# A change to a kernel

A Trainium2 kernel in raw Bass. Each change is traced through the code before it is run; then its result is given, and at the end why.

## The inputs

From the reference program:

~~~python
kernel_name = 'mk_early_fusion_d1_tok_img1024_r4_a8685e'
~~~

The reference program's inputs, by name, type and shape:

~~~text
x: float32 [8, 256, 64, 2]
txt: float32 [8, 512, 256]
L0_tok_log_dt: float32 [256]
L0_tok_inv_A_real: float32 [256, 64]
L0_tok_A_imag: float32 [256, 64]
L0_tok_B_ri: float32 [256, 64, 2]
L0_attn_Wq: float32 [256, 1024]
L0_attn_Wk: float32 [256, 256]
L0_attn_Wv: float32 [256, 256]
L0_attn_Wo: float32 [1024, 256]
L0_ffn_Wr: float32 [256, 8]
L0_ffn_br: float32 [8]
L0_ffn_W1: float32 [8, 256, 512]
L0_ffn_b1: float32 [8, 512]
L0_ffn_W2: float32 [8, 512, 256]
L0_ffn_b2: float32 [8, 256]
~~~

## The kernel

This version passes the check below. Parts that the changes do not touch are left out, as marked.

~~~python
import math
from contextlib import ExitStack
import numpy as np
import concourse.bass as bass
from concourse import mybir
P = 128
NB, SEQ, D = 8, 768, 256
IMG, TXT = 256, 512
NS = 64
HEADS, KV, DH = 16, 4, 64
GH = HEADS // KV
TT = SEQ // P
IT = IMG // P
KC = D // P
TOK = NB * SEQ
NE, FF, TOPK = 8, 512, 2
FC = FF // P
EPS = 1e-5
LOADED = (5 * KC + 2) * 16
NIT = NB * KV
STRIDE = TOK + P
# ... lines 22 to 27 stand in the diff
I32 = mybir.dt.int32
U32 = mybir.dt.uint32
ALU = mybir.AluOpType
ACT = mybir.ActivationFunctionType
AX = mybir.AxisListType
def hold(eng, sem, value):
    eng.wait_ge(sem, value)
    eng.nop(nofuse=True)
class Tally:
    def __init__(self, eng, sem, base=0):
        self.eng, self.sem, self.base, self.n = eng, sem, base, 0
# ... lines 39 to 42 left out
    def link(self, ins):
        self.eng.wait_ge(self.sem, self.base + self.mark(ins))
def token_rows(img_d, c):
    return img_d[c].rearrange("r d -> (r d)").rearrange("(q x b) -> x q b", x=16, b=64)
def normalise_rows(v, k, x, ln, tiles):
    st, mv, ve, y, y2 = ln
    some = slice(tiles[0], tiles[-1] + 1)
    for t in tiles:
        k.mark(v.bn_stats(st[:, t, :], x[:, t, :]))
    v.wait_ge(k.sem, k.base + k.n)
    for t in tiles:
        k.mark(v.bn_aggr(mv[:, t, :], st[:, t, :]))
    v.wait_ge(k.sem, k.base + k.n)
    k.link(v.tensor_scalar(ve[:, some], mv[:, some, 1], EPS, None, ALU.add))
# ... lines 57 to 63 left out
    for t in tiles:
        last = v.tensor_scalar(x[:, t, :], x[:, t, :], mv[:, t, 0:1], y[:, t:t + 1], ALU.subtract, ALU.mult)
    return last
def vandermonde(nc, sem, io, ident, img_d, wq, wk, wv, wr, br, loaded, x0, ln, x_in, text_ready):
    AN, BN = 4, 64
    GM = NB * AN
    HH = IMG // P
# ... lines 71 to 74 left out
    with ExitStack() as ctx:
        def sb(name, shape, dt=F32):
            return ctx.enter_context(nc.sbuf_tensor(name, shape, dt))
        wre, wim = sb("wre", [P, P, BN + 1]), sb("wim", [P, P, BN + 1])
        kt = sb("kt", [P, HH * 32, BN])
# ... lines 80 to 94 left out
        sq = kt[:].rearrange("p q b -> p (q b)").rearrange("p (r x) -> p r x", r=2)
        def square(r, n):
            return sq[:, r, 0:P * n].rearrange("p (h n) -> p h n", n=n)
        ps = ctx.enter_context(nc.psum_tensor("ps_v", [P, 8, 512], F32))
# ... lines 99 to 105 left out
        with nc.Block() as block:
            @block.sync
            def _(sp):
                sp.dma_start(logdt[:], io["log_dt"].rearrange("(a p) -> p a", p=P), allow_slow_non_contiguous=True).then_inc(loaded_a, 16)
                sp.dma_start(inva[:], io["inv_A_real"].rearrange("(a p) n -> p a n", p=P)).then_inc(loaded_a, 16)
                sp.dma_start(aim[:], io["A_imag"].rearrange("(a p) n -> p a n", p=P)).then_inc(loaded_a, 16)
                sp.dma_start(bri[:], io["B_ri"].rearrange("(a p) n r -> p a n r", p=P)).then_inc(loaded_a, 16)
                for c in range(NB):
                    sp.dma_start(cnat[:, c], io["x"][c].rearrange("(a p) n r -> p a n r", p=P)).then_inc(loaded_c, 16)
                for c in range(KC):
                    rows = slice(P * c, P * c + P)
                    sp.dma_start(wv[:, c], io["Wv"][rows]).then_inc(loaded, 16)
                    for h in range(2):
                        half = slice(DH // 2 * h, DH // 2 * (h + 1))
                        for w, name in ((wk, "Wk"), (wq, "Wq")):
                            sp.dma_start(w[:, c, h].rearrange("p (x d) -> p x d", d=DH // 2),
                                         io[name][rows].rearrange("p (x d) -> p x d", d=DH)[:, :, half]).then_inc(loaded, 16)
                sp.dma_start(wr[:], io["Wr"].rearrange("(k p) n -> p k n", p=P)).then_inc(loaded, 16)
                sp.dma_start(br[:], io["br"].unsqueeze(0).to_broadcast([P, NE])).then_inc(loaded, 16)
                sp.dma_start(x0[:, IT:TT, :], io["txt"][0].rearrange("(t p) d -> p t d", p=P)).then_inc(x_in, 16)
                for q in range(4):
                    sp.wait_ge(bank_out, 2 * (q + 1))
                    for n in (q, q + 4):
                        sp.dma_start(token_rows(img_d, 0)[:, 8 * n:8 * n + 8, :], kt[0:P:NB, 8 * n:8 * n + 8, :]).then_inc(stored, 16)
                sp.wait_ge(stored, 16 * 8)
                sp.wait_ge(loaded, LOADED)
            @block.gpsimd
            def _(pool):
                pool.memset(ident[:], 0.0).then_inc(id_ready, 1)
# ... lines 135 to 138 left out
            def _(act):
# ... lines 140 to 150 left out
                for q in range(4):
                    act.wait_ge(bank_full, q + 1)
                    for n in (q, q + 4):
                        act.activation(kt[:, 8 * n:8 * n + 8, :], ps[:, n].rearrange("p (q b) -> p q b", b=BN), ACT.Copy).then_inc(bank_out, 1)
            @block.tensor
            def _(pe):
                pe.wait_ge(id_ready, 2)
                pe.wait_ge(loaded_c, 16 * NB)
                for q in range(4):
                    for k in range(4):
                        c, r = (4 * q + k) // 2, k % 2
                        last = pe.transpose(ps[:, 1 + q, P * k:P * k + P], cnat[:, c].rearrange("p a n r -> p (a n) r")[:, :, r], ident[:])
                    last.then_inc(tr_c, 1)
                pe.wait_ge(nat_ready, 1)
                b2v = b2[:].rearrange("p a n r -> p (a n) r")
                for k, src in enumerate((zre[:], zim[:], b2v[:, :, 0], b2v[:, :, 1])):
                    last = pe.transpose(ps[:, 0, P * k:P * k + P], src, ident[:])
                last.then_inc(tr_z, 1)
                pe.wait_ge(ct_ready, 4)
                for q in range(4):
                    pe.wait_ge(g_ready, q + 1)
                    for k in range(8):
                        for j in range(4):
                            h = 4 * (8 * q + k) + j
                            for n, (g, w) in enumerate(((gre, wre), (gim, wim))):
                                for half in range(2):
                                    lo = NS * half
                                    last = pe.matmul(ps[GM * j:GM * j + GM, 4 * half + q, BN * k:BN * k + BN],
                                                     g[lo:lo + NS, h].rearrange("p a c -> p (a c)"),
                                                     w[lo:lo + NS, h, 0:BN], start=(n == 0), stop=(n == 1))
                    last.then_inc(bank_full, 1)
            @block.vector
            def _(v):
# ... lines 184 to 189 left out
                link(v.tensor_scalar(kf, tk, MAGIC, None, ALU.subtract))
# ... lines 191 to 223 left out
                def cmul(ore, oim, ar, ai, br, bi):
                    n = ore.shape[2]
                    t1, t2, t3, t4 = (tm[k][:, 0:P * n].rearrange("p (h n) -> p h n", n=n) for k in range(4))
                    mark(v.tensor_tensor(t1, ar, br, ALU.mult))
                    mark(v.tensor_tensor(t2, ai, bi, ALU.mult))
                    mark(v.tensor_tensor(t3, ar, bi, ALU.mult))
                    link(v.tensor_tensor(t4, ai, br, ALU.mult))
                    mark(v.tensor_tensor(ore, t1, t2, ALU.subtract))
# ... lines 232 to 238 left out
                for stage, k in enumerate(SQUARE):
# ... lines 240 to 245 left out
                    link(v.tensor_tensor(wre[:, :, even], square(0, k // 2), square(1, k // 2), ALU.subtract))
# ... lines 247 to 253 left out
                for q in range(4):
# ... lines 255 to 258 left out
                    br, bi = (b[:, heads].unsqueeze(3).to_broadcast(shape) for b in (bare, baim))
                    mark(v.tensor_tensor(t1, br, cr, ALU.mult))
                    mark(v.tensor_tensor(t2, bi, ci, ALU.mult))
                    mark(v.tensor_tensor(t3, br, ci, ALU.mult))
                    link(v.tensor_tensor(t4, bi, cr, ALU.mult))
                    mark(v.tensor_tensor(gre[:, heads], t1, t2, ALU.add))
                    v.tensor_tensor(gim[:, heads], t4, t3, ALU.subtract).then_inc(g_ready, 1)
                    v.wait_ge(g_ready, q + 1)
                v.wait_ge(x_in, 16)
                normalise_rows(v, Tally(v, text_dve), x0, ln, range(IT, TT)).then_inc(text_ready, 1)
    return kt
def load_rows(eng, oT, oT_d, oT_in, b, q):
    oT_b = oT_d.rearrange("(b g) p h s -> b p g h s", g=KV)[b]
    for half in range(2):
# ... lines 273 to 279 stand in the diff
    NQ, NJ = P // QD, SEQ // QD
    HALFSTEPS = STEPS // 2
    RING = 4
    HH = DH // 2
    TURN = [(0, 0), (0, 1), (1, 0), (1, 1)]
    Q_JOBS = [("q", c, h) for c, h in TURN]
    K_JOBS = [("k", c, h) for c, h in TURN]
# ... lines 287 to 300 left out
    LINKS = 6
    NORMS = 2 * TT + 15
    Q_MOVES, K_MOVES, V_MOVES, V_STORES = 4, 4, NQ, NQ
    with ExitStack() as ctx:
        def sb(name, shape, dt=F32):
            return ctx.enter_context(nc.sbuf_tensor(name, shape, dt))
        table = sb("a_table", [P, 2, SEQ])
        st, mv, ve, y, y2 = ln
        xT = sb("a_xT", [P, KC, SEQ])
# ... lines 310 to 319 stand in the diff
        prob = sb("a_prob", [P, RING, SEQ])
        o = sb("a_o", [P, 2, TT, NQ, QD])
        inv_d = nc.dram_tensor("inv_d", (QD, NQ, QD), F32, kind="Internal").ap()
        q_d = nc.dram_tensor("q_d", (P, 2, SEQ), F32, kind="Internal").ap()
        v_d = nc.dram_tensor("v_d", (2, KV, QD, NQ, TT, DH), F32, kind="Internal").ap()
        S = ctx.enter_context(nc.psum_tensor("ps_s", [P, 2, 2, 512], F32))
        O = ctx.enter_context(nc.psum_tensor("ps_o", [P, NQ, 512], F32))
        table_in, norm_dve, norm_ready = sem("a_table_in"), sem("a_norm_dve"), sem("a_norm_ready")
# ... lines 328 to 387 left out
        def rotate(eng, job, c, number, scratch, made, free):
            done, base = part[job], number * LINKS
# ... lines 390 to 396 left out
            eng.wait_ge(done, base + 4)
            for f in free:
                eng.wait_ge(*f)
            eng.tensor_tensor(out[:, 0, tok], scratch[0], scratch[1], ALU.subtract).then_inc(done, 1)
            eng.tensor_tensor(out[:, 1, tok], scratch[2], scratch[3], ALU.add).then_inc(done, 1)
            eng.wait_ge(done, base + LINKS)
        def stats(eng, n, at):
            k = Tally(eng, norm_dve, n * NORMS)
# ... lines 405 to 411 left out
            if at == 0:
                eng.wait_ge(x_in, n * 32 + 32)
# ... lines 414 to 418 left out
            elif at == 2:
                eng.wait_ge(norm_dve, k.base + k.n)
                for t in range(TT):
                    k.mark(eng.bn_aggr(mv[:, t, :], st[:, t, :]))
                eng.wait_ge(norm_dve, k.base + k.n)
# ... lines 424 to 426 left out
            elif at == 3:
                eng.wait_ge(norm_dve, k.base + k.n)
# ... lines 429 to 431 left out
        with nc.Block() as block:
            @block.sync
            def _(sp):
                def load(b):
                    sp.dma_start(x[:, 0:IT, :], img_d[b].rearrange("(t p) d -> p t d", p=P)).then_inc(x_in, 16)
                    sp.dma_start(x[:, IT:TT, :], io["txt"][b].rearrange("(t p) d -> p t d", p=P)).then_inc(x_in, 16)
                def move_k(par, g):
                    for r in range(2):
                        for h in range(2):
                            at = DH * r + HH * h
# ... lines 442 to 447 left out
                def load_q(par, i):
                    hold(sp, q_stored, i * 16)
                    for r in range(2):
                        for h in range(2):
                            at = DH * r + HH * h
                            sp.dma_start(qT[at:at + HH, par], q_d[:, h, :].rearrange("(j p) s -> p j s", p=HH)).then_inc(q_in[par], 16)
                def store_v(b):
                    hold(sp, x_out, v_made(b))
                    pause(sp, v_in, (b - 1) * (KV * V_MOVES * 16))
                    for n in range(NQ):
                        sp.dma_start(v_d[b % 2, :, :, n].rearrange("g r t d -> r g t d"), vraw[QD * n:QD * n + QD]).then_inc(v_stored, 16)
                def move_v(b, g):
                    pause(sp, pv_done, (b * KV + g) * NJ)
                    hold(sp, v_stored, b * (V_STORES * 16) + V_STORES * 16)
                    for q in range(NQ):
                        sp.dma_start(vrep[QD * q:QD * q + QD], v_d[b % 2, g]).then_inc(v_in, 16)
                def move_inv(i):
                    hold(sp, inv_ready, i + 1)
                    for q in range(NQ):
                        sp.dma_start(inv_d[:, q, :], invT[QD * q:QD * q + QD, :]).then_inc(inv_stored, 16)
                    hold(sp, inv_stored, i * (16 * NQ) + 16 * NQ)
                    pause(sp, o_done, i)
                    for c in range(2):
                        sp.dma_start(invrow[DH * c:DH * c + DH].rearrange("p h t q s -> p (h t q s)"),
                                     inv_d[HALFSTEPS * c:HALFSTEPS * c + HALFSTEPS].rearrange("n q s -> (n q s)").unsqueeze(0).to_broadcast([DH, HALFSTEPS * P])).then_inc(inv_in, 16)
                def store(i):
                    hold(sp, o_done, i + 1)
                    sp.dma_start(oT_d[i], o[:].rearrange("p h t q s -> p h (t q s)")).then_inc(o_stored, 16)
                def iteration(b, g):
                    i = b * KV + g
                    if first_it(i):
                        hold(sp, x_done, IMAGE_AT + 1)
                        hold(sp, rows_stored, (NB - 1) * 16)
                        load(1)
                    if g == KV - 2 and b + 2 < NB:
                        hold(sp, x_done, job_no(b, 1, len(JOBS[1])))
                        load(b + 2)
# ... lines 485 to 502 left out
                    if not first_it(i):
                        store(i - 1)
                def next_stage():
                    hold(sp, x_out, job_no(NB, 0, 0))
                    hold(sp, part["q"], NIT * (2 * LINKS))
                    hold(sp, part["k"], NB * (2 * LINKS))
                    for par in range(2):
                        hold(sp, k_in[par], NB * 2 * (K_MOVES * 16))
                    hold(sp, q_stored, (NIT - 1) * 16)
# ... lines 512 to 517 stand in the diff
                    store(NIT - 1)
                    hold(sp, o_stored, NIT * 16)
                sp.dma_start(x[:, 0:IT, :], img_d[0].rearrange("(t p) d -> p t d", p=P)).then_inc(x_in, 16)
                sp.dma_start(table[:], io["rotary"]).then_inc(table_in, 16)
                for c in range(1, NB):
                    sp.dma_start(token_rows(img_d, c), kt[c:P:NB]).then_inc(rows_stored, 16)
                for r in (1, 0):
                    hold(sp, part["k"], (2 - r) * LINKS)
                    for h in range(2):
                        at = DH * r + HH * h
                        sp.dma_start(kT[at:at + HH, 0, :], kp[0:HH, h, HALF * r:HALF * r + HALF]).then_inc(k_in[0], 16)
                hold(sp, part["q"], 2 * LINKS)
                for j in (0, 2, 1, 3):
                    for r in range(2):
                        for h in range(2):
                            at = DH * r + HH * h
                            sp.dma_start(qT[at:at + HH, 0, j, :], qp[HH * j:HH * j + HH, h, :]).then_inc(q_first[j], 16)
                loop(sp, iteration, drain)
            @block.tensor
            def _(pe):
                def project(X, job, c, h, xn, g):
                    if job == "text":
                        for m in range(TT - IT):
                            last = pe.transpose(X[:, P * m:P * m + P], x[:, IT + m, P * c:P * c + P], ident[:])
                    elif job == "image":
                        for m in range(4):
                            last = pe.transpose(X[:, P * m:P * m + P], x[:, m % IT, P * (m // IT):P * (m // IT) + P], ident[:])
                    elif job == "n":
                        for m in range(4):
                            k, t = (4 * c + m) // TT, (4 * c + m) % TT
                            last = pe.transpose(X[:, P * m:P * m + P], x[:, t, P * k:P * k + P], ident[:])
                    elif job == "v":
                        for t in range(2):
                            tok = slice(P * (2 * c + t), P * (2 * c + t) + P)
                            for k in range(KC):
                                last = pe.matmul(X[:, KV * DH * t:KV * DH * (t + 1)], xn[:, k, tok], wv[:, k, :], start=(k == 0), stop=(k == KC - 1))
                    else:
                        for k in range(KC):
                            w = wq[:, k, h, P * g:P * g + P] if job == "q" else wk[:, k, h, :]
                            last = pe.matmul(X[:, 0:HALF], w, xn[:, k, HALF * c:HALF * c + HALF], start=(k == 0), stop=(k == KC - 1))
                    last.then_inc(x_done, 1)
                def scores(b, g, s):
# ... lines 560 to 567 left out
                    for r in range(2):
                        rows = slice(DH * r, DH * r + DH)
                        last = pe.matmul(S[:, s % 2, r, 0:HALF], qT[rows, par, 2 * hp + c, P * t:P * t + P], kT[rows, par, :], start=True, stop=True)
                    last.then_inc(scores_ready, 1)
                def values(par, j):
                    for c in range(2):
                        for q in range(NQ):
                            rows = slice(QD * q, QD * q + QD)
                            last = pe.matmul(O[DH * c:DH * c + DH, q, 0:HALF], vrep[rows, j % NQ, j // NQ, :], keys(par, c, j, rows),
                                             start=(j == 0), stop=(j == NJ - 1))
                    last.then_inc(pv_done, 1)
# ... lines 579 to 586 left out
                def iteration(b, g):
                    i = b * KV + g
                    for s in range(STEPS):
# ... lines 590 to 592 left out
                        for bb, gg, n, (job, c, h) in jobs_at(b, g, s):
                            if n < NQ and (bb or gg):
                                pe.wait_ge(o_out, (bb * KV + gg) * NQ + (n + 1 - NQ))
                            pe.wait_ge(x_out, job_no(bb, gg, n - NQ + 1))
                            if (job, c) == ("n", 0):
                                pe.wait_ge(norm_ready, bb + 2)
                            project(O[:, n % NQ], job, c, h, xT, (gg + 2) % KV)
                def drain():
                    for n in range(NJ // GROUP):
                        group(NB - 1, KV, n)
                pe.wait_ge(text_ready, 1)
                pe.wait_ge(loaded, LOADED)
                for n, (job, c, h) in enumerate(FIRST):
                    if n == IMAGE_AT:
                        pe.wait_ge(norm_ready, 1)
                    wait(pe, x_out, n if n in (2, IMAGE_AT + 1) else n - NQ + 1)
# ... lines 609 to 614 stand in the diff
                    act.wait_ge(x_done, n + 1)
                    if free:
                        act.wait_ge(*free)
                    if job == "text":
                        out = act.activation(xT[:, c, IT * P:SEQ], X, ACT.Copy)
                    elif job == "image":
                        out = act.activation(xT[:, :, 0:IT * P], X.rearrange("p (k s) -> p k s", k=KC), ACT.Copy)
                    elif job == "n":
                        out = act.activation(xT[:].rearrange("p c s -> p (c s)")[:, 4 * P * c:4 * P * (c + 1)], X, ACT.Copy)
                    elif job == "v":
                        out = act.activation(vraw[:, :, 2 * c:2 * c + 2, :].rearrange("p g t d -> p t g d"), X.rearrange("p (t g d) -> p t g d", t=2, g=KV), ACT.Copy)
                    elif job == "q":
                        out = act.activation(raw[:, c, h, :], X[:, 0:HALF], ACT.Copy, scale=DH ** -0.5)
# ... lines 628 to 630 left out
                def exps(i, par, s):
                    act.wait_ge(max_ready, i * STEPS + s + 1)
                    wait(act, t_ready, i * STEPS + s - RING + 1)
                    act.activation(prob[:, s % RING, :].rearrange("p (r k) -> p r k", r=2), S[:, s % 2, :, 0:HALF], ACT.Exp,
# ... lines 635 to 641 left out
                def copies(b, g, s):
                    for bb, gg, n, (job, c, h) in jobs_at(b, g, s):
# ... lines 644 to 650 left out
                        evacuate(O[:, n % NQ], job_no(bb, gg, n), job, c, h, free)
# ... lines 652 to 665 left out
                def drain():
                    exps(NIT - 1, 1, STEPS - 1)
                    for q in range(NQ):
                        copy_o(NIT - 1, q)
                for n, (job, c, h) in enumerate(FIRST):
                    free = (part["q"], (2 - c) * LINKS) if n >= FIRST_AT["q1"] and h == 0 else None
                    evacuate(O[:, n % NQ], n, job, c, h, free)
                loop(act, iteration, drain)
            @block.gpsimd
            def _(pool):
                scratch = [prod[:, n, :] for n in range(4)]
                def normalise(n):
                    for at in range(3, 6):
                        stats(pool, n, at)
                    hold(pool, norm_dve, n * NORMS + NORMS)
                    for t in range(TT):
                        last = pool.tensor_scalar(x[:, t, :], x[:, t, :], mv[:, t, 0:1], y[:, t:t + 1], ALU.subtract, ALU.mult)
                    last.then_inc(norm_ready, 1)
                def scale_o(i):
                    pool.wait_ge(o_out, i * NQ + NQ)
# ... lines 686 to 703 left out
            @block.vector
            def _(v):
                def maxima(i, s):
                    v.wait_ge(scores_ready, i * STEPS + s + 1)
                    v.tensor_reduce(nmax[:, s % RING:s % RING + 1], S[:, s % 2, :, 0:HALF], AX.XY, ALU.max, negate=True).then_inc(max_ready, 1)
# ... lines 709 to 713 left out
                def invert(i, par):
                    wait(v, inv_stored, i * (16 * NQ))
# ... lines 716 to 736 left out
                v.wait_ge(x_in, 32)
                k = Tally(v, norm_dve)
                normalise_rows(v, k, x, ln, range(IT)).then_inc(norm_ready, 1)
                v.nop().then_inc(norm_dve, NORMS - k.n)
                v.memset(inv[:], 1.0).then_inc(set_ready, 1)
                v.wait_ge(set_ready, 1)
                v.wait_ge(table_in, 16)
                for job, c, number in (("k", 1, 0), ("k", 0, 1), ("q", 1, 0), ("q", 0, 1)):
# ... lines 745 to 751 stand in the diff
    st, mv = sb("r_st", [P, TT, 6]), sb("r_mv", [P, TT, 2])
    ve, sd, y, y2, rstd = (sb(f"r_s{n}", [P, TT]) for n in range(5))
    xn = sb("r_xn", [P, 2, TT, DX])
    xT = sb("r_xT", [P, KC, SEQ])
    lg, m8, i8 = sb("r_lg", [P, TT, NE]), sb("r_m8", [P, TT, 8]), sb("r_i8", [P, TT, 8], U32)
    top = sb("r_top", [P, TT, TOPK])
    hot = sb("r_hot", [P, TOPK, TT, NE])
    mask, off, slot = sb("r_mask", [P, TT, NE]), sb("r_off", [P, TT, NE]), sb("r_slot", [P, TT, NE])
    pick = sb("r_pick", [P, TOPK, TT, NE])
    posf = sb("r_posf", [P, TOPK, TT])
    idx = sb("r_idx", [P, 2, TOPK, TT], U32)
    gr = sb("r_gr", [P, TT])
    tile_no, pairs, pads = sb("r_tile_no", [P, NT]), sb("r_pairs", [P, NT]), sb("r_pads", [P, DX])
    full, needs_dve = sb("r_full", [P, 1]), sem("r_needs_dve")
    tok_i = sb("r_tok_i", [P, NB, TT], I32)
    dl, ex, den = (sb(f"r_g{n}", [P, TT]) for n in range(3))
# ... lines 768 to 775 stand in the diff
    table_dve, zeroed = sem("r_table_dve"), [sem(f"r_zeroed{q}") for q in range(2)]
    h_stored, tail_ready, placed = sem("r_h_stored"), sem("r_tail_ready"), sem("r_placed")
    norm_dve, pick_dve, place_dve = sem("r_norm_dve"), sem("r_pick_dve"), sem("r_place_dve")
    scattered = [sem(f"r_scattered{q}") for q in range(2)]
    TURN_AT, LOGITS_AT, COUNTS_AT = 1, 3, 4
    NORM, PICK, PLACE = 2 * TT + 4, 2 * TT + 4, TT + 7
    def loop(iteration, drain, eng):
        iteration(0, 0)
        with eng.Fori(0, (NB - 2) // 2) as k:
            iteration(k * 2 + 1, 1)
            iteration(k * 2 + 2, 0)
# ... lines 787 to 792 stand in the diff
        assert NE == NB
        for b in range(NB):
            if b + 1 < NB:
                sp.wait_ge(oT_free, b * TT + 3)
                load_rows(sp, oT, oT_d, oT_in, b + 1, (b + 1) % 2)
# ... lines 798 to 803 stand in the diff
            row = sp.value_load(tail_i[0:1, x:x + 1], min_val=x * STRIDE, max_val=x * STRIDE + TOK)
            sp.dma_start(xs_d[bass.ds(row, P), :], pads[:]).then_inc(zeroed[0], 16)
        sp.wait_ge(table_ready, 1)
    @block.gpsimd
    def _(pool):
        pool.memset(ones[:], 1.0).then_inc(const, 1)
        pool.wait_ge(const, 1)
        pool.affine_select(out=below[:], in_=ones[:], compare_op=ALU.is_gt, fill=0.0, base=0,
                           pattern=[[1, P]], channel_multiplier=-1).then_inc(const, 1)
        pool.iota(eight[:], [[1, NE]], base=0, channel_multiplier=0, allow_small_or_imprecise_dtypes=True).then_inc(const, 1)
        pool.iota(base[:], [[STRIDE, NE]], base=0, channel_multiplier=0, allow_small_or_imprecise_dtypes=True).then_inc(const, 1)
        pool.iota(tile_no[:], [[1, NT]], base=0, channel_multiplier=0, allow_small_or_imprecise_dtypes=True).then_inc(const, 1)
        pool.memset(pads[:], 0.0).then_inc(const, 1)
        pool.memset(xn[:, :, :, D + 5:DX], 0.0).then_inc(const, 1)
        pool.iota(tok_i[:], [[SEQ, NB], [P, TT]], base=0, channel_multiplier=1).then_inc(const, 1)
        pool.wait_ge(const, 6)
        pool.memset(pads[:, D + 1:D + 1 + TOPK], -2.0).then_inc(const, 1)
        pool.iota(pads[:, D:D + 1].bitcast(I32), [[0, 1]], base=TOK, channel_multiplier=1).then_inc(const, 1)
        pool.iota(pairs[:, 1:NT], [[16, NT // 2], [0, 2]], base=0, channel_multiplier=0, allow_small_or_imprecise_dtypes=True).then_inc(const, 1)
        pool.nop().then_inc(xn_free, 2)
        def scatter(b, k, q):
            hold(pool, idx_ready, b + 2)
            for t in range(TT):
                if not (isinstance(b, int) and b == NB - 1):
                    paced = (b + 1) * TT + COUNTS_AT + 3 + t
                    hold(pool, h1_ready, min(paced, NB * TT + 3) if isinstance(b, int) else paced)
                for e in range(TOPK):
                    pool.indirect_dma_start(out=xs_d, out_offset=bass.IndirectOffsetOnAxis(ap=idx[:, q, e, t:t + 1], axis=0),
                                            in_=xn[:, q, t, :], in_offset=None).then_inc(scattered[q], 16)
            pool.wait_ge(scattered[q], k * (TT * TOPK * 16) + TT * TOPK * 16)
            if isinstance(b, int) and b >= NB - 2:
# ... lines 835 to 837 left out
                pool.nop().then_inc(placed, 1)
# ... lines 839 to 845 left out
    @block.tensor
    def _(pe):
        def project(b, q, t, beside=None):
            pe.wait_ge(oT_in[2 * q + t // 3], (b >> 1) * (KV * 16) + KV * 16)
            pe.wait_ge(h1_ready, b * TT + t + 1)
            for c in range(KV * 2):
                last = pe.matmul(A[:, t % 3, 0:D], oT[:, q, c // 2, c % 2, P * t:P * t + P], wo[:, c, :], start=(c == 0), stop=(c == KV * 2 - 1))
                if beside is not None and c >= KV * 2 - TT:
                    logits(beside, [c - (KV * 2 - TT)])
            last.then_inc(oT_free, 1)
        def turn(b, q):
            pe.wait_ge(xn_ready, b + 1)
            for n in range(3):
                for m in range(4):
                    c, t = (4 * n + m) // TT, (4 * n + m) % TT
                    last = pe.transpose(XT[:, n, P * m:P * m + P], xn[:, q, t, P * c:P * c + P], ident[:])
                last.then_inc(tr_done, 1)
        def logits(b, tiles):
# ... lines 864 to 866 left out
            for t in tiles:
                for c in range(KC):
                    last = pe.matmul(L[:, NE * t:NE * t + NE], xT[:, c, P * t:P * t + P], wr[:, c, :], start=(c == 0), stop=(c == KC - 1))
            if TT - 1 in tiles:
                last.then_inc(lg_done, 1)
        def counts(b):
            pe.wait_ge(const, 2)
            pe.wait_ge(mask_ready, b + 2)
            pe.wait_ge(idx_ready, b + 1)
            m = mask[:].rearrange("p t e -> p (t e)")
# ... lines 877 to 883 stand in the diff
                if not first(b) and t == COUNTS_AT:
                    counts(b - 1)
        def drain():
            turn(NB - 1, 1)
            logits(NB - 1, range(TT))
            counts(NB - 1)
        pe.wait_ge(wo_in, 16)
        loop(iteration, drain, pe)
    @block.scalar
    def _(act):
        def root(b):
            act.wait_ge(var_ready, b + 1)
            act.activation(sd[:], ve[:], ACT.Sqrt).then_inc(sd_ready, 1)
        def turned(b):
            for n in range(3):
                act.wait_ge(tr_done, b * 3 + n + 1)
                act.activation(xT[:].rearrange("p c s -> p (c s)")[:, 512 * n:512 * n + 512], XT[:, n], ACT.Copy).then_inc(xT_ready, 1)
# ... lines 901 to 912 stand in the diff
                if not isinstance(b, int):
# ... lines 914 to 921 stand in the diff
            exp_gap(NB - 1)
            act.wait_ge(tail_ready, 1)
            for x in range(1, NE, 2):
                row = act.value_load(tail_i[0:1, x:x + 1], min_val=x * STRIDE, max_val=x * STRIDE + TOK)
                act.dma_start(xs_d[bass.ds(row, P), :], pads[:]).then_inc(zeroed[1], 16)
        loop(iteration, drain, act)
    @block.vector
    def _(v):
        def add(b, q, t):
            if t == 0:
# ... lines 932 to 941 stand in the diff
            hold(v, norm_dve, k.base + k.n)
            for t in range(TT):
                k.mark(v.bn_aggr(mv[:, t, :], st[:, t, :]))
            v.wait_ge(norm_dve, k.base + k.n)
            v.tensor_scalar(ve[:], mv[:, :, 1], EPS, None, ALU.add).then_inc(var_ready, 1)
            v.wait_ge(sd_ready, b + 1)
            k.link(v.reciprocal(y[:], sd[:]))
            k.link(v.tensor_tensor(y2[:], y[:], y[:], ALU.mult))
            k.link(v.tensor_tensor(y2[:], y2[:], ve[:], ALU.mult))
            k.link(v.tensor_scalar(y2[:], y2[:], -0.5, 1.5, ALU.mult, ALU.add))
            assert k.n == NORM
            v.tensor_tensor(rstd[:], y[:], y2[:], ALU.mult).then_inc(rstd_ready, 1)
# ... lines 954 to 960 stand in the diff
            v.wait_ge(lg_done, b + 1)
            k.mark(v.tensor_tensor(lg[:], L[:, 0:TT * NE].rearrange("p (t e) -> p t e", e=NE), br[:].unsqueeze(1).to_broadcast([P, TT, NE]), ALU.add))
            hold(v, pick_dve, k.base + k.n)
            for t in range(TT):
                k.mark(v.max(m8[:, t, :], lg[:, t, :]))
            hold(v, pick_dve, k.base + k.n)
            for t in range(TT):
                k.mark(v.max_index(i8[:, t, :], m8[:, t, :], lg[:, t, :]))
            v.wait_ge(pick_dve, k.base + k.n)
# ... lines 970 to 973 left out
            v.wait_ge(pick_dve, k.base + k.n)
            assert k.n == PICK
            v.tensor_tensor(mask[:], hot[:, 0], hot[:, 1], ALU.add).then_inc(mask_ready, 1)
            v.tensor_tensor(dl[:], m8[:, :, 1], m8[:, :, 0], ALU.subtract).then_inc(gap_ready, 1)
        def place(b, q):
# ... lines 979 to 982 left out
            v.tensor_copy(xn[:, q, :, D].bitcast(I32), tok_i[:, b, :])
            v.tensor_copy(xn[:, q, :, D + 1:D + 1 + TOPK], top[:])
            v.tensor_copy(xn[:, q, :, D + 3], gr[:])
            v.tensor_tensor(xn[:, q, :, D + 4], ex[:], gr[:], ALU.mult)
            v.wait_ge(count_done, b + 1)
            k.link(v.tensor_copy(off[:, 0, :], run[:]))
            for t in range(TT):
                out = off[:, t + 1, :] if t < TT - 1 else run[:]
# ... lines 991 to 994 left out
            v.wait_ge(place_dve, k.base + k.n)
            k.mark(v.tensor_reduce(posf[:], pick[:], AX.X, ALU.add))
            v.wait_ge(place_dve, k.base + k.n)
            assert k.n == PLACE, k.n
            v.tensor_copy(idx[:, q], posf[:]).then_inc(idx_ready, 1)
        def iteration(b, q):
            for t in range(TT + 1):
                add(b, q, t)
                if not first(b) and t == LOGITS_AT:
                    choose(b - 1)
                if not first(b) and t == COUNTS_AT:
                    place(b - 1, 1 - q)
            norm(b, q)
        def drain():
            choose(NB - 1)
            place(NB - 1, 1)
            v.tensor_copy(tail_i[:], run[:]).then_inc(tail_ready, 1)
            k = Tally(v, needs_dve)
            k.link(v.tensor_scalar(full[:], off[:, 0, 0:1], 1.0 / P, -1.0, ALU.mult, ALU.add))
            k.link(v.tensor_scalar(needs_i[:], tile_no[:, 0:AHEAD], full[:], 1.0, ALU.is_gt, ALU.add))
            tile_table(v, sb, table_dve, run, base, tile_no, pairs, exp_i, src_i, held_by, adds_i, table_ready).then_inc(adds_ready, 1)
        v.nop().then_inc(h1_ready, 3)
# ... lines 1017 to 1019 left out
        v.tensor_copy(run[:], base[:]).then_inc(run_ready, 1)
        v.wait_ge(run_ready, 1)
        loop(iteration, drain, v)
    return placed, h_stored
def tile_table(v, sb, dve, run, base, j, pairs, exp_i, src_i, held_by, adds_i, rows_ready):
# ... lines 1025 to 1030 left out
    link(v.tensor_tensor(n[:], run[:], base[:], ALU.subtract))
# ... lines 1032 to 1042 left out
    link(v.tensor_tensor(start[:], j[:], start[:], ALU.subtract))
# ... lines 1044 to 1047 left out
    v.tensor_scalar(src_i[:], start[:], run[:, NE - 1:NE], None, ALU.min).then_inc(rows_ready, 1)
    link(v.tensor_tensor(turn[:, 1:NT], e[:, 1:NT], e[:, 0:NT - 1], ALU.is_gt))
    return v.scalar_tensor_tensor(out=adds_i[:, 1:NT], in0=turn[:, 1:NT], scalar=16.0, in1=pairs[:, 1:NT], op0=ALU.mult, op1=ALU.add)
def experts(nc, block, sb, PS, sem, io, ident, xs_d, acc_d, exp_i, src_i, needs_i, held_by, adds_i, weights, placed, h_stored, table_ready, adds_ready):
    RING = 4
# ... lines 1053 to 1058 left out
    X, H, Y = PS[:, 0:2], PS[:, 2:4], PS[:, 4:6]
    x_in, w1_in = ([sem(f"e_{n}_in{q}") for q in range(RING)] for n in ("x", "w1"))
# ... lines 1061 to 1081 left out
    def _(sp):
        def load(j, n):
            if isinstance(j, int) and j < AHEAD:
                needs = sp.value_load(at(needs_i, j), min_val=1, max_val=2)
                hold(sp, placed, needs)
            row = sp.value_load(at(src_i, j), min_val=0, max_val=SLOTS - P)
            sp.dma_start(x[:, n, :], xs_d[bass.ds(row, P), :]).then_inc(x_in[n], 16)
        def load_w1(j, n):
            ex = sp.value_load(at(exp_i, j), min_val=0, max_val=NE - 1)
            sp.dma_start(w1[:, n], io["W1"][bass.ds(ex, 1)].rearrange("o (c p) f -> p (o c) f", p=P)).then_inc(w1_in[n], 16)
# ... lines 1092 to 1094 left out
        def tile(j, n):
# ... lines 1096 to 1101 left out
            if isinstance(j, int) and j == AHEAD - RING - 1:
                sp.wait_ge(placed, 2)
# ... lines 1104 to 1107 left out
    def _(pe):
        def turn_x(j, n):
            q = n % 2
            pe.wait_ge(x_in[n], (j >> 2) * 16 + 16)
            wait(pe, xT_ready, j - 1)
            for c in range(KC):
                last = pe.transpose(X[:, q, P * c:P * c + P], x[:, n, P * c:P * c + P], ident[:])
            last.then_inc(xt_done, 1)
        def up(j, n):
# ... lines 1117 to 1120 left out
            for f in range(FC):
                for c in range(KC):
                    last = pe.matmul(H[:, q, P * f:P * f + P], w1[:, n, c, P * f:P * f + P], xT[:, q, P * c:P * c + P], start=(c == 0), stop=(c == KC - 1))
            last.then_inc(h_done, 1)
        def down(j, q, ex):
            pe.wait_ge(hT_ready, j + 1)
            wait(pe, y_ready, j - 1)
            for c in range(FC):
                last = pe.matmul(Y[:, q, 0:D], hT[:, q, P * c:P * c + P], w2[:, bass.ds(ex, 1), c, :], start=(c == 0), stop=(c == FC - 1))
            last.then_inc(y_done, 1)
# ... lines 1131 to 1142 left out
    @block.scalar
    def _(act):
        def copy_x(j, q):
            act.wait_ge(xt_done, j + 1)
            wait(act, h_done, j - 1)
            act.activation(xT[:, q, :], X[:, q, 0:D], ACT.Copy).then_inc(xT_ready, 1)
        def relu_h(j, n):
# ... lines 1150 to 1153 left out
            for f in range(FC):
                last = act.activation(hT[:, q, P * f:P * f + P], H[:, q, P * f:P * f + P], ACT.Relu, bias=b1_now[:, n, f:f + 1], scale=1.0)
            last.then_inc(hT_ready, 1)
# ... lines 1157 to 1163 left out
    @block.gpsimd
    def _(pool):
        def tile(j, n):
            q = n % 2
            if not (isinstance(j, int) and j < 3):
                others = pool.value_load(at(adds_i, j), min_val=16, max_val=(NT // 2 + 1) * 16)
# ... lines 1170 to 1176 left out
            pool.indirect_dma_start(out=acc_d, out_offset=bass.IndirectOffsetOnAxis(ap=row_i[:, n:n + 1], axis=0),
                                    in_=y[:, n, :], in_offset=None, compute_op=ALU.add, bounds_check=TOK - 1, oob_is_err=False).then_inc(added[q], 16)
        pool.wait_ge(adds_ready, 1)
        pool.wait_ge(h_stored, 16 * NB)
        loop(pool, tile)
    @block.vector
    def _(v):
        def bias_h(j, n):
            ex = v.value_load(at(exp_i, j), min_val=0, max_val=NE - 1)
            wait(v, hT_ready, j - RING + 1)
            v.tensor_copy(b1_now[:, n, :], b1[:, bass.ds(ex, 1), :].rearrange("p o f -> p (o f)")).then_inc(b1_ready, 1)
        def bias_y(j, n):
            q = n % 2
            ex = v.value_load(at(exp_i, j), min_val=0, max_val=NE - 1)
            v.wait_ge(y_done, j + 1)
            v.tensor_tensor(y[:, n, :], Y[:, q, 0:D], b2[:, bass.ds(ex, 1), :].rearrange("p o f -> p (o f)"), ALU.add).then_inc(bias_ready, 1)
            hold(v, bias_ready, j + 1)
            v.tensor_scalar(y[:, n, :], y[:, n, :], gate[:, n:n + 1], None, ALU.mult).then_inc(y_ready, 1)
        def gates(j, n):
            hold(v, x_in[n], (j >> 2) * 16 + 16)
            if not (isinstance(j, int) and j < RING):
                hold(v, added[n % 2], ((j - RING) >> 1) * 16 + 16)
            v.tensor_copy(row_i[:, n:n + 1], x[:, n, D:D + 1].bitcast(U32))
            v.tensor_tensor(is_it[:, n, :], x[:, n, D + 1:D + 1 + TOPK], held_by[:, bass.ds(j, 1)].to_broadcast([P, TOPK]), ALU.is_equal).then_inc(gate_dve, 1)
            hold(v, gate_dve, j * 2 + 1)
            v.tensor_tensor(share[:, n, :], is_it[:, n, :], x[:, n, D + 3:D + 3 + TOPK], ALU.mult).then_inc(gate_dve, 1)
# ... lines 1203 to 1209 left out
        hold(v, table_ready, 1)
        loop(v, tile)
        bias_y(NT - 1, (NT - 1) % RING)
def program(nc, x, txt, log_dt, inv_A_real, A_imag, B_ri, Wq, Wk, Wv, Wo, Wr, br, W1, b1, W2, b2, rotary, out):
    io = dict(x=x, txt=txt, log_dt=log_dt, inv_A_real=inv_A_real, A_imag=A_imag, B_ri=B_ri, Wo=Wo, Wr=Wr, br=br,
              W1=W1, b1=b1, W2=W2, b2=b2, rotary=rotary, Wq=Wq, Wk=Wk, Wv=Wv)
    img_d = nc.dram_tensor("img_d", (NB, IMG, D), F32, kind="Internal").ap()
    oT_d = nc.dram_tensor("oT_d", (NIT, P, 2, SEQ), F32, kind="Internal").ap()
    acc_d = out.rearrange("b s d -> (b s) d")
    xs_d = nc.dram_tensor("xs_d", (SLOTS, DX), F32, kind="Internal").ap()
    with ExitStack() as ctx:
        def sb(name, shape, dt=F32):
            return ctx.enter_context(nc.sbuf_tensor(name, shape, dt))
        def sem(name):
            return ctx.enter_context(nc.semaphore(name))
        ident = sb("ident", [P, P])
        wr, br = sb("wr", [P, KC, NE]), sb("br", [P, NE])
# ... lines 1227 to 1232 stand in the diff
                return held.enter_context(nc.sbuf_tensor(name, shape, F32))
            wq, wk, wv = early("wq", [P, KC, 2, HEADS * DH // 2]), early("wk", [P, KC, 2, KV * DH // 2]), early("wv", [P, KC, KV * DH])
            loaded = sem("loaded")
            x0 = early("a_x", [P, TT, D])
# ... lines 1237 to 1245 stand in the diff
        needs_i = sb("needs_i", [P, AHEAD], I32)
        adds_i, adds_ready = sb("adds_i", [P, NT], I32), sem("adds_ready")
        weights = (sb("ew2", [P, NE, FC, D]), sb("eb1", [P, NE, FC]), sb("eb2", [P, NE, D]))
# ... lines 1249 to 1255 stand in the diff
    inv_freq = (f(1.0) / f(10000.0) ** (np.arange(0, DH, 2, dtype=f) / f(DH))).astype(f)
    angle = inv_freq[:, None] * np.arange(SEQ, dtype=f)[None, :]
    return np.ascontiguousarray(np.tile(np.stack([np.cos(angle), np.sin(angle)], 1), (P // (DH // 2), 1, 1)).astype(f))
_INS = ["x", "txt", "L0_tok_log_dt", "L0_tok_inv_A_real", "L0_tok_A_imag", "L0_tok_B_ri",
        "L0_attn_Wq", "L0_attn_Wk", "L0_attn_Wv", "L0_attn_Wo",
        "L0_ffn_Wr", "L0_ffn_br", "L0_ffn_W1", "L0_ffn_b1", "L0_ffn_W2", "L0_ffn_b2"]
def kernel(**inputs):
# ... lines 1263 to 1272 left out
    args.append(nc.dram_tensor("out_0_dram", (NB, SEQ, D), F32, kind="ExternalOutput").ap())
# ... lines 1274 to 1276 left out
~~~

## The check

Each version is built for the chip and then run in the instruction-level simulator with its race detector on. The run must end, and the outputs must be finite and agree with the reference within bounds. A version can fail by a data race, a semaphore race, a deadlock, NaN or inf, wrong values, a read of memory that it has not written, or a refusal by the build. The simulator fills memory that was never written with NaN and refuses most reads of bytes that still belong to an earlier tile.

## Change 1, to the kernel above

~~~diff
--- before.py
+++ after.py
@@ -22,6 +22,7 @@
 SLOTS = NE * STRIDE
 NT = TOK * TOPK // P + NE - 1
 AHEAD = 8
+AHEAD_T = 3
 DX = D + 8
 F32 = mybir.dt.float32
 F32R = mybir.dt.float32r
@@ -273,7 +274,7 @@
         tok = slice(SEQ // 2 * half, SEQ // 2 * (half + 1))
         for g in range(KV):
             eng.dma_start(oT[:, q, g, :, tok], oT_b[:, g, :, tok]).then_inc(oT_in[2 * q + half], 16)
-def attention(nc, sem, io, ident, img_d, oT_d, wq, wk, wv, loaded, kt, wo, oT, wo_in, oT_in, x, ln, x_in, text_ready):
+def attention(nc, sem, io, ident, img_d, oT_d, wq, wk, wv, loaded, kt, wo, oT, wo_in, oT_in, oT_free, h0, h_in, x, ln, x_in, text_ready):
     STEPS = GH * TT
     HALF = SEQ // 2
     QD = 32
@@ -310,10 +311,11 @@
         raw = sb("a_raw", [P, 4, 2, HALF])
         prod = sb("a_prod", [P, 4, HALF])
         qp, kp = sb("a_qp", [P, 2, SEQ]), sb("a_kp", [P, 2, SEQ])
+        vraw = sb("a_vraw", [P, KV, TT, DH])
         probT = sb("a_probT", [P, NJ, STEPS, QD])
         qT = sb("a_qT", [P, 2, GH, SEQ])
         kT = sb("a_kT", [P, 2, HALF])
-        vraw, vrep = sb("a_vraw", [P, KV, TT, DH]), sb("a_vrep", [P, NQ, TT, DH])
+        vrep = sb("a_vrep", [P, NQ, TT, DH])
         nmax, rsum = sb("a_nmax", [P, RING]), sb("a_rsum", [P, 2, STEPS])
         inv, invT = sb("a_inv", [P, QD]), sb("a_invT", [P, QD])
         invrow = sb("a_invrow", [P, 2, TT, NQ, QD])
@@ -512,6 +514,8 @@
                     hold(sp, q_in[1], q_loads(NIT - 1))
                     sp.dma_start(wo[:], io["Wo"].rearrange("(k p) n -> p k n", p=P)).then_inc(wo_in, 16)
                     load_rows(sp, oT, oT_d, oT_in, 0, 0)
+                    sp.dma_start(h0[:, 0:IT, :], img_d[0].rearrange("(t p) d -> p t d", p=P)).then_inc(h_in[0], 16)
+                    sp.dma_start(h0[:, IT:TT, :], io["txt"][0].rearrange("(t p) d -> p t d", p=P)).then_inc(h_in[0], 16)
                 def drain():
                     next_stage()
                     move_inv(NIT - 1)
@@ -609,6 +613,12 @@
                     project(O[:, n % NQ], job, c, h, xT, 0 if n < FIRST_AT["q1"] else 1)
                 pe.wait_ge(x_out, FIRST_AT["q1"])
                 loop(pe, iteration, drain)
+                pe.wait_ge(wo_in, 16)
+                pe.wait_ge(oT_in[0], KV * 16)
+                for t in range(AHEAD_T):
+                    for c in range(KV * 2):
+                        last = pe.matmul(S[:, t // 2, t % 2, 0:D], oT[:, 0, c // 2, c % 2, P * t:P * t + P], wo[:, c, :], start=(c == 0), stop=(c == KV * 2 - 1))
+                    last.then_inc(oT_free, 1)
             @block.scalar
             def _(act):
                 def evacuate(X, n, job, c, h, free):
@@ -745,7 +755,7 @@
                     rotate(v, job, c, number, [prod[:, n, :] for n in range(4)], FIRST.index((job, c, 1)) + 1, [])
                 v.wait_ge(rows_stored, (NB - 1) * 16)
                 loop(v, iteration, drain)
-def route(nc, block, sb, PS, sem, io, ident, img_d, oT_d, xs_d, acc_d, oT, oT_in, wo_in, h1, run, base, exp_i, src_i, tail_i, needs_i, held_by, adds_i, wo, wr, br, weights, weights_in, table_ready, adds_ready):
+def route(nc, block, sb, PS, sem, io, ident, img_d, oT_d, xs_d, acc_d, oT, oT_in, oT_free, wo_in, h0, h_in, h1, run, base, exp_i, src_i, tail_i, needs_i, held_by, adds_i, wo, wr, br, weights, weights_in, table_ready, adds_ready):
     w2, b1, b2 = weights
     below, ones = sb("r_below", [P, P]), sb("r_ones", [P, P])
     eight = sb("r_eight", [P, NE])
@@ -768,8 +778,7 @@
     A, XT, L = PS[:, 0:3], PS[:, 3:6], PS[:, 6]
     C = PS[:, 7, 0:2 * TT * NE].rearrange("p (r t e) -> p r t e", r=2, t=TT)
     const = sem("r_const")
-    h_in = [sem(f"r_h_in{q}") for q in range(2)]
-    oT_free, h1_ready, var_ready, sd_ready, xn_ready = (sem(f"r_{n}") for n in ("oT_free", "h1_ready", "var_ready", "sd_ready", "xn_ready"))
+    h1_ready, var_ready, sd_ready, xn_ready = (sem(f"r_{n}") for n in ("h1_ready", "var_ready", "sd_ready", "xn_ready"))
     rstd_ready, run_ready, xn_free = sem("r_rstd_ready"), sem("r_run_ready"), sem("r_xn_free")
     tr_done, xT_ready, lg_done = sem("r_tr_done"), sem("r_xT_ready"), sem("r_lg_done")
     mask_ready, count_done, gap_ready, ex_ready, idx_ready = (sem(f"r_{n}") for n in ("mask_ready", "count_done", "gap_ready", "ex_ready", "idx_ready"))
@@ -787,6 +796,8 @@
         iteration(NB - 1, 1)
         drain()
     first = lambda b: isinstance(b, int) and b == 0
+    def resid(b):
+        return h0[:] if first(b) else h1[:, b - 1]
     @block.sync
     def _(sp):
         sp.nop().then_inc(oT_free, 3)
@@ -798,6 +809,8 @@
             sp.dma_start(b1[:, b], io["b1"][b].rearrange("(c p) -> p c", p=P), allow_slow_non_contiguous=True).then_inc(weights_in, 16)
             sp.dma_start(w2[:, b], io["W2"][b].rearrange("(c p) f -> p c f", p=P)).then_inc(weights_in, 16)
             sp.dma_start(b2[:, b], io["b2"][b].unsqueeze(0).to_broadcast([P, D])).then_inc(weights_in, 16)
+            sp.wait_ge(h1_ready, b * TT + (TT + 3))
+            sp.dma_start(acc_d[bass.ds(b * SEQ, SEQ), :].rearrange("(t p) d -> p t d", p=P), resid(b)).then_inc(h_stored, 16)
         sp.wait_ge(weights_in, 3 * NE * 16)
         sp.wait_ge(tail_ready, 1)
         for x in range(0, NE, 2):
@@ -877,7 +890,7 @@
             pe.matmul(C[:, 0].rearrange("p t e -> p (t e)"), below[:], m, start=True, stop=True)
             pe.matmul(C[:, 1].rearrange("p t e -> p (t e)"), ones[:], m, start=True, stop=True).then_inc(count_done, 1)
         def iteration(b, q):
-            for t in range(TT):
+            for t in range(AHEAD_T if first(b) else 0, TT):
                 project(b, q, t, b - 1 if not first(b) and t == LOGITS_AT else None)
                 if not first(b) and t == TURN_AT:
                     turn(b - 1, 1 - q)
@@ -901,12 +914,9 @@
         def exp_gap(b):
             act.wait_ge(gap_ready, b + 1)
             act.activation(ex[:], dl[:], ACT.Exp).then_inc(ex_ready, 1)
-        def store(b):
-            act.wait_ge(h1_ready, b * TT + (TT + 3))
-            act.dma_start(acc_d[bass.ds(b * SEQ, SEQ), :].rearrange("(t p) d -> p t d", p=P), h1[:, b]).then_inc(h_stored, 16)
         def load(b, q):
-            act.dma_start(h1[:, b, 0:IT, :], img_d[b].rearrange("(t p) d -> p t d", p=P)).then_inc(h_in[q], 16)
-            act.dma_start(h1[:, b, IT:TT, :], io["txt"][b].rearrange("(t p) d -> p t d", p=P)).then_inc(h_in[q], 16)
+            act.dma_start(resid(b)[:, 0:IT, :], img_d[b].rearrange("(t p) d -> p t d", p=P)).then_inc(h_in[q], 16)
+            act.dma_start(resid(b)[:, IT:TT, :], io["txt"][b].rearrange("(t p) d -> p t d", p=P)).then_inc(h_in[q], 16)
         def iteration(b, q):
             if not first(b):
                 turned(b - 1)
@@ -914,8 +924,6 @@
                     load(b + 1, 1 - q)
                 exp_gap(b - 1)
             root(b)
-            store(b)
-        load(0, 0)
         load(1, 1)
         def drain():
             turned(NB - 1)
@@ -932,10 +940,10 @@
                 v.wait_ge(h_in[q], (b >> 1) * 32 + 32)
             if t < TT:
                 v.wait_ge(oT_free, b * TT + t + 4)
-                v.tensor_tensor(h1[:, b, t, :], A[:, t % 3, 0:D], h1[:, b, t, :], ALU.add).then_inc(h1_ready, 1)
+                v.tensor_tensor(resid(b)[:, t, :], A[:, t % 3, 0:D], resid(b)[:, t, :], ALU.add).then_inc(h1_ready, 1)
             if t > 0:
                 hold(v, h1_ready, b * TT + t + 3)
-                v.bn_stats(st[:, t - 1, :], h1[:, b, t - 1, :]).then_inc(norm_dve, 1)
+                v.bn_stats(st[:, t - 1, :], resid(b)[:, t - 1, :]).then_inc(norm_dve, 1)
         def norm(b, q):
             k = Tally(v, norm_dve, b * NORM)
             k.n = TT
@@ -954,7 +962,7 @@
             v.wait_ge(rstd_ready, b + 1)
             v.wait_ge(xn_free, b + 1)
             for t in range(TT):
-                last = v.tensor_scalar(xn[:, q, t, 0:D], h1[:, b, t, :], mv[:, t, 0:1], rstd[:, t:t + 1], ALU.subtract, ALU.mult)
+                last = v.tensor_scalar(xn[:, q, t, 0:D], resid(b)[:, t, :], mv[:, t, 0:1], rstd[:, t:t + 1], ALU.subtract, ALU.mult)
             last.then_inc(xn_ready, 1)
         def choose(b):
             k = Tally(v, pick_dve, b * PICK)
@@ -1227,6 +1235,8 @@
         with ExitStack() as ahead:
             wo = ahead.enter_context(nc.sbuf_tensor("wo", [P, KV * 2, D], F32))
             oT = ahead.enter_context(nc.sbuf_tensor("r_oT", [P, 2, KV, 2, SEQ], F32))
+            h0 = ahead.enter_context(nc.sbuf_tensor("r_h0", [P, TT, D], F32))
+        oT_free, h_in = sem("r_oT_free"), [sem(f"r_h_in{q}") for q in range(2)]
         wo_in, oT_in = sem("r_wo_in"), [sem(f"r_oT_in{q}") for q in range(4)]
         with ExitStack() as held:
             def early(name, shape):
@@ -1237,9 +1247,9 @@
             ln = early("a_st", [P, TT, 6]), early("a_mv", [P, TT, 2]), early("a_ve", [P, TT]), early("a_y", [P, TT]), early("a_y2", [P, TT])
             x_in, text_ready = sem("a_x_in"), sem("a_text_ready")
             kt = vandermonde(nc, sem, io, ident, img_d, wq, wk, wv, wr, br, loaded, x0, ln, x_in, text_ready)
-            attention(nc, sem, io, ident, img_d, oT_d, wq, wk, wv, loaded, kt, wo, oT, wo_in, oT_in, x0, ln, x_in, text_ready)
-        room = sb("room", [P, KV * 2 * D + 2 * KV * 2 * SEQ])
-        h1 = sb("h1", [P, NB, TT, D])
+            attention(nc, sem, io, ident, img_d, oT_d, wq, wk, wv, loaded, kt, wo, oT, wo_in, oT_in, oT_free, h0, h_in, x0, ln, x_in, text_ready)
+        room = sb("room", [P, KV * 2 * D + 2 * KV * 2 * SEQ + TT * D])
+        h1 = sb("h1", [P, NB - 1, TT, D])
         run, base = sb("run", [P, NE]), sb("base", [P, NE])
         exp_i, src_i = sb("exp_i", [P, NT], I32), sb("src_i", [P, NT], I32)
         tail_i, held_by = sb("tail_i", [P, NE], I32), sb("held_by", [P, NT])
@@ -1249,7 +1259,7 @@
         PS = ctx.enter_context(nc.psum_tensor("ps_r", [P, 8, 512], F32))
         table_ready = sem("r_table_ready")
         with nc.Block() as block:
-            placed, h_stored = route(nc, block, sb, PS, sem, io, ident, img_d, oT_d, xs_d, acc_d, oT, oT_in, wo_in, h1, run, base, exp_i, src_i, tail_i, needs_i, held_by, adds_i, wo, wr, br, weights, sem("weights_in"), table_ready, adds_ready)
+            placed, h_stored = route(nc, block, sb, PS, sem, io, ident, img_d, oT_d, xs_d, acc_d, oT, oT_in, oT_free, wo_in, h0, h_in, h1, run, base, exp_i, src_i, tail_i, needs_i, held_by, adds_i, wo, wr, br, weights, sem("weights_in"), table_ready, adds_ready)
             experts(nc, block, sb, PS, sem, io, ident, xs_d, acc_d, exp_i, src_i, needs_i, held_by, adds_i, weights, placed, h_stored, table_ready, adds_ready)
 def rotary_tables():
     f = np.float32
~~~

### Trace

1. The diff, in order.
- `AHEAD_T = 3`.
- `attention` gains `oT_free, h0, h_in`.
- `vraw` moves ahead of `probT` in the allocation order.
- `next_stage` loads `h0` with two DMAs on `h_in[0]`.
- PE, after its attention loop, computes three output projections into `S` and increments `oT_free`.
- `route` takes the new arguments, no longer makes `h_in` and `oT_free`, and gains `resid`.
- The store of the residual moves from act to sp.
- PE's first trip starts at t=3; act drops `store(b)` and `load(0, 0)`.
- v's `add` and `norm` use `resid`.
- `program` adds `h0`, grows `room`, and shrinks `h1` to NB-1.

2. Byte layout from the start of `ahead`. `wo` takes 0..8192, `oT` 8192..57344 and `h0` 57344..63488. The held stack restarts at the same place: wq to 8192, wk 10240, wv 12288, x0 18432, ln 18696, table 24840, xT 30984, raw 43272, prod 49416, qp 55560, kp 61704, vraw 67848, then `probT`. So `h0` lies over `kp` and the front of `vraw`. `probT`, which PE still reads in its drain, starts above 63488; small alignment padding does not change that.

3. Is `kp` still in use when `h0` lands? Its writers are rotations, held by `hold(sp, part["k"], NB * (2 * LINKS))`. Its readers are the moves into `kT`, held by `k_in[par]` at 8·2·64 = 1024 for each parity: 16 turns of four moves at 16. Both holds precede the new DMAs on sp.

4. Is `vraw` still in use? Act writes it, and `hold(sp, x_out, job_no(NB, 0, 0))` covers every evacuation. Its readers are the `store_v` DMAs. `next_stage` shows no hold on `v_stored`, but `move_v` does: `b * (V_STORES * 16) + V_STORES * 16`, 512 for b=7. The call site is left out. Yet `drain` on sp issues no `move_v`, so the copies for b=7 come from the loop and their hold runs on sp before `next_stage`. The value 512 needs all 32 stores, so no read of `vraw` is outstanding.

5. Does shifting `probT` by 6144 bytes disturb `kt`? `kt` sits at 18696+66560 = 85256..101640. `probT` was over it before and now spans 67848..141576, covering it still. v waits `rows_stored` before its loop. `vraw` ends at 67848, and `qT` begins at 141576. No new early writer touches `kt`.

6. PE's early projections. `S` is the first PSUM tensor of attention, banks 0-3, with `O` in 4-7. t=0,1,2 goes to `S[:,0,0]`, `S[:,0,1]`, `S[:,1,0]`, banks 0,1,2. `A = PS[:, 0:3]` reads `A[:, t % 3]`, banks 0,1,2. Width 256 fp32 fits one bank, and each group has its own bank with start on c=0. The physical bytes match under the new name.

7. Could v or act still read `S` there? The last `exps(NIT-1, 1, 23)` reads `S[:, 1]`, and bank 2 is part of it. PE's drain first runs `group(NB - 1, KV, n)`, whose matmuls consume `probT` of all 24 steps. The body of `group` is left out, but those values descend from the last Exp, which itself followed `max_ready`; any valid wait for `probT` therefore covers both reads of `S`. Nothing printed uses `S` later.

8. Operands of those matmuls. `wo_in` at 16 is one DMA. `oT_in[0]` at 64 is four DMAs of tokens 0..383, exactly tiles 0,1,2 of buffer 0. Could this deadlock? sp's `next_stage` waits for events before PE's tail, then issues the loads; nothing in it waits for `oT_free`. PE then proceeds, and sp's `move_inv` and `store` depend on v, pool and act.

9. `oT_free` counting. After attention it is 3, and sp's nop makes 6. v at t=0,1,2 waits 4,5,6. Can PE's `project(0,0,3)` meet one of these instead? It waits `h1_ready` ≥ 4, which is the nop's 3 plus v's add at t=0, itself behind `oT_free` ≥ 4, so the nop must come first. At t=3 v waits 7, which is PE's first route projection. sp for b=1 waits 9: 6 plus t=3,4,5, all of batch 0. For b=1, t=0 v waits 10. The old numbering is intact to the end.

10. PE bank reuse: `project(0,0,3)` rewrites bank 0 after `h1_ready` 4, when v's add at t=0 has completed. `t // 3` = 1 waits `oT_in[1]` at 64. The logits and turns are for non-first batches, and their loop still runs t=0..5.

11. `h_in[0]`: the two attention DMAs give 32, v's need for b=0. Could load(2) on the same semaphore fill it? Act issues that in trip 1 after `turned(0)`, which needs PE's transposes of `xn`, which need v's norm(0), after the wait. b=2 then needs 64. `load(1, 1)` uses `h_in[1]`. The sources `img_d[0]` and `txt[0]` were complete or external; `stored` was waited in the first block.

12. `resid`: b=0 gives `h0`, b=1 gives `h1[:, 0]`, the loop's last load(7) gives `h1[:, 6]`, the last of seven. With k=0 the index k·2 is 0. Other code indexes by b-1 in the same way, in `tok_i[:, b, :]`. Slicing the result gives views of the same shapes as before.

13. `room` is 2048+12288+1536 floats, 63488 bytes, covering `wo`, `oT` and `h0`. `h1` loses those same 6144 bytes, so the route's total is unchanged.

14. Store on sp: the wait is 6b+9, where 3+6(b+1) arrives after the last add of b. Does it block sp in a cycle? Rows of b were loaded in sp's trip b-1, or in attention for b=0, and residual loads for later batches are act's. At b=7 the value is 51, then sp passes to `tail_ready`. Eight increments of 16 still reach pool's `16 * NB`, and neither h0 nor h1 slots are overwritten.

15. The removed act wait on `h1_ready`: did it guard `ex` or `xT`? `exp_gap(b)` waits `gap_ready`, issued by v after `place(b-1)` has read `ex`; the Trainium skill calls VectorE's queue strict FIFO. `turned(b)` waits `tr_done`, issued by PE after `logits(b-1)`, and the skill's TensorE page has matmuls complete in program order. `sd` and `ve` keep `sd_ready` and `var_ready`. New load targets were never read. Nothing loses its order.

16. Weighing: no fault found. The riskiest access is the `h0` DMA over `vraw`, closed by `hold(sp, v_stored, ...)` in `move_v`; next is PE's write to `S`, which rests on the waits in `group`. The forecast is a pass.

Verdict before the run: it passes the check (chance of passing: 85 in 100).

### Result

The version read memory that it had not written, or went out of bounds.

~~~text
RuntimeError: Attempt to read data for psum tensor ps_r (id: 4) accessed memory that's potentially conflicting with
  - ps_s (line 327, 
~~~

## Trying a fix

The message, cut after `line 327,`, reports a read through `ps_r` of bytes that the simulator still assigns to `ps_s`; 327 is the allocation of `ps_s`, not the read. The change's new PE tail writes tiles 0, 1 and 2 through `S[:, t // 2, t % 2, 0:D]`, and `v` in `add` reads them as `A[:, t % 3, 0:D]`, with `A = PS[:, 0:3]`. Both name banks 0 to 2, but no instruction wrote them through `ps_r`, since PE's first route trip now starts at t=3. Writer and reader need one tensor. `wo`, `oT` and `h0` already have that through `ahead`. Taking `PS` there too, and writing it in the tail, leaves every route access alone. No other printed handover between blocks changes its tensor's name.

~~~diff
--- before.py
+++ after.py
@@ -275,5 +275,5 @@
         for g in range(KV):
             eng.dma_start(oT[:, q, g, :, tok], oT_b[:, g, :, tok]).then_inc(oT_in[2 * q + half], 16)
-def attention(nc, sem, io, ident, img_d, oT_d, wq, wk, wv, loaded, kt, wo, oT, wo_in, oT_in, oT_free, h0, h_in, x, ln, x_in, text_ready):
+def attention(nc, sem, io, ident, img_d, oT_d, wq, wk, wv, loaded, kt, wo, oT, wo_in, oT_in, oT_free, h0, h_in, PS, x, ln, x_in, text_ready):
     STEPS = GH * TT
     HALF = SEQ // 2
@@ -618,5 +618,5 @@
                 for t in range(AHEAD_T):
                     for c in range(KV * 2):
-                        last = pe.matmul(S[:, t // 2, t % 2, 0:D], oT[:, 0, c // 2, c % 2, P * t:P * t + P], wo[:, c, :], start=(c == 0), stop=(c == KV * 2 - 1))
+                        last = pe.matmul(PS[:, t, 0:D], oT[:, 0, c // 2, c % 2, P * t:P * t + P], wo[:, c, :], start=(c == 0), stop=(c == KV * 2 - 1))
                     last.then_inc(oT_free, 1)
             @block.scalar
@@ -1237,4 +1237,5 @@
             oT = ahead.enter_context(nc.sbuf_tensor("r_oT", [P, 2, KV, 2, SEQ], F32))
             h0 = ahead.enter_context(nc.sbuf_tensor("r_h0", [P, TT, D], F32))
+            PS = ahead.enter_context(nc.psum_tensor("ps_r", [P, 8, 512], F32))
         oT_free, h_in = sem("r_oT_free"), [sem(f"r_h_in{q}") for q in range(2)]
         wo_in, oT_in = sem("r_wo_in"), [sem(f"r_oT_in{q}") for q in range(4)]
@@ -1248,5 +1249,5 @@
             x_in, text_ready = sem("a_x_in"), sem("a_text_ready")
             kt = vandermonde(nc, sem, io, ident, img_d, wq, wk, wv, wr, br, loaded, x0, ln, x_in, text_ready)
-            attention(nc, sem, io, ident, img_d, oT_d, wq, wk, wv, loaded, kt, wo, oT, wo_in, oT_in, oT_free, h0, h_in, x0, ln, x_in, text_ready)
+            attention(nc, sem, io, ident, img_d, oT_d, wq, wk, wv, loaded, kt, wo, oT, wo_in, oT_in, oT_free, h0, h_in, PS, x0, ln, x_in, text_ready)
         room = sb("room", [P, KV * 2 * D + 2 * KV * 2 * SEQ + TT * D])
         h1 = sb("h1", [P, NB - 1, TT, D])
@@ -1257,5 +1258,4 @@
         adds_i, adds_ready = sb("adds_i", [P, NT], I32), sem("adds_ready")
         weights = (sb("ew2", [P, NE, FC, D]), sb("eb1", [P, NE, FC]), sb("eb2", [P, NE, D]))
-        PS = ctx.enter_context(nc.psum_tensor("ps_r", [P, 8, 512], F32))
         table_ready = sem("r_table_ready")
         with nc.Block() as block:
~~~

Tiles 0 to 2 are written and read through `ps_r`, in the same banks as before. `ahead` closes before `ps_v` is made, so all eight banks are free again for `ps_s` and `ps_o`, and the route and experts take no other PSUM. The risk is that `ps_r` spans `ps_o` while act may still read it; the tail writes only banks 0 to 2 and `ps_o` is in banks 4-7, which keeps them apart. The waits and counts do not change. A fault hidden behind the first read is the other risk. Chance of passing: 84 in 100.

The patched version passed the check.

The pass bears out that the writer and reader had to share one tensor, and the check accepts the early `ps_r` although its banks are also those of `ps_v`, `ps_s` and `ps_o`; the patched version was not run on a chip. The matmuls, waits and likely the banks stay the same, so the patch only quiets the check: it changes which tensor the checker takes as owner of the bytes, not the data flow. It gives up no part of the change and adds no wait.

## Why change 1 failed

The deciding rule comes from the stated check, with the message: written bytes belong to the tensor that wrote them, and most reads through another tensor are refused. Before the change, `project` wrote all six tiles through `A`, the view that `v` reads.

On a chip (not run) the old form would likely be harmless. `ps_s` holds four banks and likely starts at bank 0, giving banks 0, 1 and 2. The Trainium skill's PSUM page says the written bits belong to physical PSUM, so tensors aliasing a bank share them. `oT_free` orders the read after the matmuls.

The trace in hindsight. Step 6 went wrong. It matched `S[:,0,0]`, `S[:,0,1]`, `S[:,1,0]` to `A[:, t % 3]` by bank and ended "The physical bytes match under the new name", assuming that equal addresses suffice. The printed code shows two separate allocations, `"ps_s"` and `"ps_r"`.

A contrast stood in the same change. `h0`, like `wo` and `oT` before it, is allocated once in `ahead` and passed both to `attention` and to `route`. The patched version gives `PS` the same path.

Step 16 then ranked PE's write to `S` as a risk only for waits, never for its name. The byte layout of step 2 and the counts of steps 9 and 14 hold.

To carry over. When work is moved ahead of the block that consumes it, check that the early writer and the later reader use the same allocated tensor, and do not stop at equal PSUM banks: this checker refuses most reads through another tensor's name even where the bytes and the semaphore order agree.
